# A change to a kernel

A Trainium2 kernel in raw Bass. Each change is traced through the code before it is run; then its result is given, and at the end why.

## The inputs

From the reference program:

~~~python
kernel_name = 'mk_lm_tower_d1_tok_ids256_r4_a6a9c9'
~~~

The reference program's inputs, by name, type and shape:

~~~text
x: int32 [4, 512]
L0_tok_emb_table: float32 [50257, 5, 64]
L0_attn_wq: float32 [1024, 64]
L0_attn_wkv: float32 [128, 64]
L0_attn_wo: float32 [64, 1024]
L0_attn_q_norm_w: float32 [64]
L0_attn_k_norm_w: float32 [64]
L0_ffn_sW1: float32 [64, 64]
L0_ffn_sb1: float32 [64]
L0_ffn_sW2: float32 [64, 128]
L0_ffn_sb2: float32 [128]
L0_ffn_sW3: float32 [128, 64]
L0_ffn_sb3: float32 [64]
L0_ffn_eW1: float32 [4, 64, 128]
L0_ffn_eb1: float32 [4, 128]
L0_ffn_eW2: float32 [4, 128, 64]
L0_ffn_eb2: float32 [4, 64]
L0_ffn_eW3: float32 [4, 64, 64]
L0_ffn_eb3: float32 [4, 64]
L0_ffn_gW: float32 [64, 4]
L0_ffn_gb: float32 [4]
~~~

## The kernel

This version passes the check below. Parts that the changes do not touch are left out, as marked.

~~~python
import concourse.bass as bass
import concourse.mybir as mybir
import numpy as np
from contextlib import ExitStack
FP32 = mybir.dt.float32
I32 = mybir.dt.int32
ALU = mybir.AluOpType
ACT = mybir.ActivationFunctionType
AX = mybir.AxisListType
B, S, D = 4, 512, 64
C = 5
H = 16
PAIRS = H // 2
P = 128
TILES = S // P
SLOTS = S // P
WIN = 2 * P
E, EH1, EH2, SH1, SH2 = 4, 128, 64, 64, 128
LN_EPS, RMS_EPS = 1e-5, 1.1920929e-07
def _columns(parts):
    at, where = 0, {}
    for name, width in parts:
        where[name] = (at, width)
        at += width
    return where, at
EARLY, EARLY_W = _columns([("ident", P), ("cos", TILES * D), ("sin", TILES * D), ("qn", D), ("kn", D), ("ident2", D)])
LATE, LATE_W = _columns([("wo", PAIRS * D), ("eW2", E * EH2), ("sW3", D), ("eW3", 2 * P), ("eb1", E),
                         ("eb2", 2), ("sb2", 1), ("sb1", 1), ("eb3", E * D), ("sb3", D), ("before", E * E)])
W64, W64_W = _columns([("wq", H * D), ("wkv", 2 * D), ("sW1", SH1), ("eW1", E * EH1), ("sW2", SH2), ("gW", E)])
NORM = {what: i for i, what in enumerate([("x", 0), ("x", 1), ("x", 2), ("f", 0), ("x", 3), ("f", 1), ("f", 2),
                                          ("f", 3)])}
def build(nc, tok, table, early_d, late_d, w64_d, gb_d, out):
    with ExitStack() as ctx:
        def sb(name, shape, dt=FP32):
            return ctx.enter_context(nc.sbuf_tensor(name, shape, dt))
        def sem(name):
            return ctx.enter_context(nc.semaphore(name))
        idx = sb("idx", [P, B * SLOTS], I32)
        emb = sb("emb", [P, B, 2 * SLOTS, C * D])
        early = sb("early", [P, EARLY_W])
        late = sb("late", [P, LATE_W])
        w64 = sb("w64", [D + 1, W64_W])
        ones = sb("ones", [P, D])
        gs = sb("gs", [P, D])
        shift = sb("shift", [P, 2])
        h = sb("h", [P, B, SLOTS, D])
        xc = sb("xc", [P, SLOTS, D])
        sq = sb("sq", [P, SLOTS, D])
        xn = sb("xn", [P, SLOTS, D])
        stat = sb("stat", [P, 8, SLOTS])
        xT = sb("xT", [D, S])
        fxT = sb("fxT", [D + 1, S])
        kq = sb("kq", [P, 4, TILES, D])
        kstat = sb("kstat", [P, 5, TILES])
        ktok = sb("ktok", [P, TILES, 2, D])
        kst = [sb(f"kst{i}", [P, 2, S]) for i in range(2)]
        v = [sb(f"v{i}", [P, TILES, D]) for i in range(2)]
        qsq = [sb(f"qsq{i}", [P, H, D]) for i in range(2)]
        qstat = [sb(f"qstat{i}", [P, 5, H]) for i in range(2)]
        qn = sb("qn", [P, TILES, H, D])
        qcos = sb("qcos", [P, H * D])
        qsin = sb("qsin", [P, H * D])
        qs = [sb(f"qs{i}", [P, TILES, H, D]) for i in range(2)]
        qst = [sb(f"qst{i}", [P, S]) for i in range(2)]
        pT = [sb(f"pT{i}", [P, 2, 4 * WIN - P]) for i in range(2)]
        pS = [sb(f"pS{i}", [P, 2, TILES - 1, P]) for i in range(2)]
        oT = sb("oT", [P, PAIRS, S])
        r0 = sb("r0", [P, S])
        nw = sb("nw", [P, S])
        def reuse(b, at, width):
            return emb[:, b, :, :].rearrange("p k c -> p (k c)")[:, at:at + width]
        yT = reuse(0, 0, S)
        hs1 = reuse(0, 0, S)[0:SH1, :]
        hs2 = reuse(0, S, S)
        he2 = reuse(0, 2 * S, 2 * S).rearrange("p (i s) -> p i s", s=S)
        gcmp = reuse(0, 4 * S, 3 * SLOTS * E * E).rearrange("p (i j e f) -> p i j e f", i=3, j=SLOTS, e=E)
        wb = reuse(1, 0, SLOTS * E * D).rearrange("p (j e d) -> p j e d", e=E, d=D)
        base = reuse(1, SLOTS * E * D, 5 * SLOTS * D).rearrange("p (i j d) -> p i j d", i=5, d=D)
        he1 = reuse(2, 0, E * S).rearrange("p (e s) -> p e s", s=S)
        fsum = reuse(2, E * S, 2 * SLOTS * D).rearrange("p (i j d) -> p i j d", i=2, d=D)
        eo2 = sb("eo2", [P, SLOTS, E, D])
        ge = sb("ge", [P, 8, SLOTS, E])
        gw = [sb(f"gw{i}", [P, SLOTS, E]) for i in range(2)]
        gst = sb("gst", [P, 6, SLOTS])
        bank = [ctx.enter_context(nc.psum_tensor(f"bank{i}", [P, 512], FP32)) for i in range(8)]
        QP0, QP1, QT, OP, DN = bank[0], bank[1], bank[2], bank[6], bank[7]
        SC = bank[3:5]
        def ffn_bank(f, stage):
            if f == B - 1:
                return bank[{"T": 0, "G": 2, "F0": 3, "F1": 4, "F2": 5, "F3": 6, "F4": 7,
                             "S0": 0, "S1": 2, "S2": 3, "L1": 4, "L2": 5, "L0": 6}[stage]]
            return {"F3": QP1, "S0": QP0, "S2": QP1, "L2": QP1}.get(stage, bank[5])
        def y_banks(b):
            return (QT, QP0) if b == B - 1 else (QP1, QP1)
        def k_bank(b):
            return bank[3] if b == 0 else QP0
        def unit(b, t, half):
            return TILES * half + t if b == 0 else 2 * TILES * b + 2 * t + half
        def turns(b, t=TILES - 1):
            return TILES * b + t + 1
        def q_bank(b, t, half):
            if b == 0:
                return bank[([3, 4, 5, 6] if half == 0 else [0, 1, 7, 5])[t]]
            return (QP0, QP1)[half]
        def ec(name):
            o, w = EARLY[name]
            return early[:, o:o + w]
        def lc(name, rows=P):
            o, w = LATE[name]
            return late[0:rows, o:o + w]
        def wc(name, rows=D):
            o, w = W64[name]
            return w64[0:rows, o:o + w]
        ident = ec("ident")
        s_idx = sem("s_idx")
        s_halo0 = [sem(f"s_halo0_{b}") for b in range(B)]
        s_h0 = sem("s_h0")
        s_emb = [sem(f"s_emb{b}") for b in range(B)]
        s_halo = [sem(f"s_halo{b}") for b in range(B)]
        s_early = sem("s_early")
        s_late = sem("s_late")
        s_w64 = sem("s_w64")
        s_ones = sem("s_ones")
        s_warm = sem("s_warm")
        s_shift = sem("s_shift")
        s_xn = sem("s_xn")
        s_xTp = sem("s_xTp")
        s_xT = sem("s_xT")
        s_fxT = sem("s_fxT")
        s_kv = sem("s_kv")
        s_kv_read = sem("s_kv_read")
        s_kn = sem("s_kn")
        s_krot = sem("s_krot")
        s_ktok = sem("s_ktok")
        s_kp = sem("s_kp")
        s_kst = sem("s_kst")
        s_q = sem("s_q")
        s_qsq = sem("s_qsq")
        s_qs = sem("s_qs")
        s_qcos = sem("s_qcos")
        s_qr = sem("s_qr")
        s_qt = sem("s_qt")
        s_qst = sem("s_qst")
        s_sc = sem("s_sc")
        s_p = sem("s_p")
        s_pv = sem("s_pv")
        s_m = sem("s_m")
        s_ps = sem("s_ps")
        s_ln = sem("s_ln")
        s_r0 = sem("s_r0")
        s_qsum = sem("s_qsum")
        s_oT = sem("s_oT")
        s_yTp = sem("s_yTp")
        s_yT = sem("s_yT")
        s_y = sem("s_y")
        s_h = sem("s_h")
        s_f1 = sem("s_f1")
        s_f1r = sem("s_f1r")
        s_f2 = sem("s_f2")
        s_f2r = sem("s_f2r")
        s_g = sem("s_g")
        s_gc = sem("s_gc")
        s_gx = sem("s_gx")
        s_ge = sem("s_ge")
        s_gp = sem("s_gp")
        s_gw = sem("s_gw")
        s_gwt = sem("s_gwt")
        s_base = sem("s_base")
        s_f3 = sem("s_f3")
        s_l3 = sem("s_l3")
        s_fin = sem("s_fin")
        s_out = sem("s_out")
        s_dve = sem("s_dve")
        s_sum = sem("s_sum")
        s_log = sem("s_log")
        s_root = sem("s_root")
        block = ctx.enter_context(nc.Block())
        HALVES = [[(0, 0, WIN), (1, WIN, WIN)], [(2, 0, WIN), (3, WIN, P)]]
        HALF_W = [2 * WIN, WIN + P]
        @block.sync
        def _(sp):
            sp.dma_start(idx[:, :], tok).then_inc(s_idx, 16)
            for b in range(B):
                sp.dma_start(emb[P - 1:P, b, SLOTS:, :],
                             table[0:1, :].unsqueeze(1).broadcast_to([1, SLOTS, C * D])).then_inc(s_halo0[b], 16)
                sp.wait_ge(s_emb[b], 16 * SLOTS)
                sp.dma_start(emb[0:P - 1, b, SLOTS:, :], emb[1:P, b, 0:SLOTS, :]).then_inc(s_halo[b], 16)
                if b == 0:
                    sp.dma_start(w64[0:D, :], w64_d).then_inc(s_w64, 16)
                    sp.dma_start(w64[D:D + 1, W64["gW"][0]:W64["gW"][0] + E], gb_d).then_inc(s_w64, 16)
# ... lines 191 to 196 left out
        def _(pool):
# ... lines 198 to 202 left out
            for b in range(B):
                for j in range(SLOTS):
                    pool.indirect_dma_start(
                        out=emb[:, b, j, :], out_offset=None, in_=table,
                        in_offset=bass.IndirectOffsetOnAxis(ap=idx[:, b * SLOTS + j:b * SLOTS + j + 1], axis=0),
                    ).then_inc(s_emb[b], 16)
            def strided(first, step, count):
                return bass.AP(tensor=first.tensor, offset=first.offset,
                               ap=[first.ap[0], [step, count], first.ap[-1]])
            def mask(n):
                own = pT[n % 2][:, :, 0:(TILES - 1) * WIN].rearrange("p h (t w) -> p h t w", w=WIN)
                for hh in range(2):
# ... lines 215 to 225 left out
                    nxt = strided(pT[n % 2][:, hh, WIN:WIN + P], WIN, TILES - 1)
                    pool.tensor_tensor(pS[n % 2][:, hh], nxt, own[:, hh, :, P:WIN], ALU.add).then_inc(s_ps, 1)
                    pool.wait_ge(s_ps, 2 * n + hh + 1)
            def base_steps(f, steps):
# ... lines 230 to 232 left out
                for i in steps:
                    if i == 0:
# ... lines 235 to 237 left out
                        pool.tensor_tensor(wb[:, :, :, :], weight, b3, ALU.mult).then_inc(s_base, 1)
                    else:
                        x, y = [(wb[:, :, 0, :], wb[:, :, 1, :]), (wb[:, :, 2, :], wb[:, :, 3, :]),
                                (base[:, 0], base[:, 1]), (base[:, 2], sb3), (base[:, 3], h[:, f, :, :])][i - 1]
                        pool.tensor_tensor(base[:, i - 1], x, y, ALU.add).then_inc(s_base, 1)
                    pool.wait_ge(s_base, 6 * f + i + 1)
            def key_stack(b):
# ... lines 245 to 247 left out
                steps = [4 * b]
                def step(ins):
                    steps[0] += 1
                    ins.then_inc(s_krot, 1)
                    pool.wait_ge(s_krot, steps[0])
                cos = ec("cos").rearrange("p (t d) -> p t d", d=D)
                sin = ec("sin").rearrange("p (t d) -> p t d", d=D)
                step(pool.tensor_tensor(kq[:, 0], kq[:, 1], cos, ALU.mult))
                for e in range(2):
                    step(pool.tensor_tensor(kq[:, 2, :, e::2], kq[:, 1, :, 1 - e::2], sin[:, :, e::2], ALU.mult))
                step(pool.tensor_tensor(kq[:, 3], kq[:, 0], kq[:, 2], ALU.add))
                for a in range(2):
                    pool.tensor_tensor(ktok[:, :, a, :], kq[:, 3], gs[:, :].unsqueeze(1).broadcast_to([P, TILES, D]),
                                       ALU.mult).then_inc(s_ktok, 1)
                    pool.wait_ge(s_ktok, 2 * b + a + 1)
            def query_cos(b, t):
                pool.wait_ge(s_qs, unit(b, t, 1) + 1)
                pool.wait_ge(s_qr, turns(b, t) - 1)
                cos = ec("cos")[:, t * D:(t + 1) * D].unsqueeze(1).broadcast_to([P, H, D])
                pool.tensor_tensor(qcos[:, :].rearrange("p (h d) -> p h d", d=D), qn[:, t], cos,
                                   ALU.mult).then_inc(s_qcos, 1)
                pool.wait_ge(s_qcos, TILES * (b - 1) + t + 1)
            def embed(b):
                pool.wait_ge(s_emb[b], 16 * SLOTS)
                pool.wait_ge(s_halo[b], 16)
                pool.wait_ge(s_halo0[b], 16)
                part = lambda i: emb[:, b, i:i + SLOTS, i * D:(i + 1) * D]
                for i in range(1, C):
                    pool.tensor_tensor(h[:, b, :, :], part(0) if i == 1 else h[:, b, :, :], part(i),
                                       ALU.add).then_inc(s_h0, 1)
                    pool.wait_ge(s_h0, (b - 1) * (C - 1) + i)
            embed(1)
            key_stack(0)
            for b in range(B):
                for p in range(PAIRS):
                    mask(b * PAIRS + p)
                    if p == 2 and b + 1 < B:
                        key_stack(b + 1)
                    elif 3 <= p <= 6 and b + 1 < B:
                        query_cos(b + 1, p - 3)
                    if p == 6 and b + 2 < B:
                        embed(b + 2)
                    if p == PAIRS - 1 and b:
                        base_steps(b - 1, range(0, 1))
                    elif p == 0 and b >= 2:
                        base_steps(b - 2, range(1, 6))
            base_steps(B - 2, range(1, 6))
            base_steps(B - 1, range(0, 6))
        @block.scalar
        def _(act):
            act.dma_start(early[:, :], early_d).then_inc(s_early, 16)
            def keep_xT(b):
                act.wait_ge(s_xTp, NORM["x", b] + 1)
                src = QP0[0:D, :].rearrange("d (j p) -> d p j", j=SLOTS)
                act.activation(xT[:, :].rearrange("d (p j) -> d p j", j=SLOTS), src, ACT.Copy).then_inc(s_xT, 1)
            def keep_fxT(f):
                act.wait_ge(s_xTp, NORM["f", f] + 1)
                if f == 0:
                    act.wait_ge(s_ones, 2)
                    act.wait_ge(s_late, 16)
                else:
                    act.wait_ge(s_f1, (E + 1) * f)
                act.activation(fxT[0:D, :], ffn_bank(f, "T")[0:D, :], ACT.Copy).then_inc(s_fxT, 1)
            def relu_first(f, i):
                act.wait_ge(s_f1, (E + 1) * f + i + 1)
                if f:
                    act.wait_ge(s_f2, 3 * f)
                if i == 0:
                    act.wait_ge(s_y, f + 1)
                dst = hs1[:, :] if i == 0 else he1[:, i - 1, :]
                rows = SH1 if i == 0 else EH1
                act.activation(dst, ffn_bank(f, f"F{i}")[0:rows, :], ACT.Relu,
                               bias=lc("sb1", SH1) if i == 0 else lc("eb1")[:, i - 1:i]).then_inc(s_f1r, 1)
            def relu_second(f, i):
                act.wait_ge(s_f2, 3 * f + i + 1)
                if f:
                    act.wait_ge(s_f3, 3 * f)
                act.activation(hs2[:, :] if i == 0 else he2[:, i - 1, :], ffn_bank(f, f"S{i}")[:, :], ACT.Relu,
                               bias=lc("sb2") if i == 0 else lc("eb2")[:, i - 1:i]).then_inc(s_f2r, 1)
            def gate_exp(f):
                act.wait_ge(s_gx, f + 1)
                act.activation(ge[:, 1], ge[:, 0], ACT.Exp).then_inc(s_ge, 1)
            def weight_exp(f):
                act.wait_ge(s_gp, f + 1)
                act.activation(ge[:, 4], ge[:, 3], ACT.Exp).then_inc(s_gw, 1)
            def ffn_middle(f, slot):
                if f >= 0:
                    if slot == 6:
                        relu_first(f, 1)
                    elif slot == 7:
                        relu_first(f, 4)
                        relu_second(f, 0)
            def ffn_end(f, slot):
                if f >= 0:
                    if slot == 4:
                        keep_fxT(f)
                    elif slot == 5:
                        relu_first(f, 0)
                        gate_exp(f)
                    elif slot == 6:
                        weight_exp(f)
                        relu_first(f, 2)
                        relu_first(f, 3)
                    elif slot == 7:
                        relu_second(f, 1)
                        relu_second(f, 2)
            def square_q(b, t, halves=(0, 1)):
                for i in halves:
                    n = unit(b, t, i)
                    act.wait_ge(s_q, n + 1)
                    if b == 0 and t >= 2:
                        act.wait_ge(s_qsum, n - 1)
                    elif b:
                        act.wait_ge(s_qsum, 2 * TILES * b if t < 2 else unit(b, t - 1, 0))
                    act.activation(qsq[t % 2][:, 8 * i:8 * i + 8, :],
                                   q_bank(b, t, i)[:, :].rearrange("p (h d) -> p h d", d=D),
                                   ACT.Square).then_inc(s_qsq, 1)
            def keep_qst(n):
                act.wait_ge(s_qt, n + 1)
                if n >= 2:
                    act.wait_ge(s_sc, 4 * (n - 1))
                act.activation(qst[n % 2][:, :], QT[:, :], ACT.Copy).then_inc(s_qst, 1)
            def keep_kst(b):
                act.wait_ge(s_kp, b + 1)
                for a in range(2):
                    rows = slice(D * a, D * a + D)
                    act.activation(kst[b % 2][rows, a, :], k_bank(b)[rows, :], ACT.Copy).then_inc(s_kst, 1)
            roots = [0]
            def root(st):
                roots[0] += 1
                act.wait_ge(s_sum, roots[0])
                act.activation(st[:, 3, :], st[:, 1, :], ACT.Ln).then_inc(s_log, 1)
                act.wait_ge(s_log, roots[0])
                act.activation(st[:, 2, :], st[:, 3, :], ACT.Exp, scale=-0.5).then_inc(s_root, 1)
            def inverse_roots(b, slot):
                if slot == 3 and b >= 2:
                    root(stat)
                if b == 1 and slot == 0:
                    root(qstat[0][:, :, 8:16])
                    root(qstat[1][:, :, 8:16])
                if slot == 7 and b + 1 < B:
                    root(stat)
                if b < B:
                    if slot == 1:
                        root(kstat)
                    elif 3 <= slot <= 6:
                        root(qstat[(slot - 3) % 2])
            def end(b, slot):
                if b < B:
                    if slot == 0:
                        keep_xT(b)
                    elif slot == 6:
                        keep_kst(b)
                    if 2 <= slot <= 5:
                        square_q(b, slot - 2)
            def near_reciprocal(n):
                act.wait_ge(s_pv, n + 1)
                if n:
                    act.wait_ge(s_oT, n)
                act.activation(r0[:, :], DN[:, :], ACT.Ln).then_inc(s_ln, 1)
                act.wait_ge(s_ln, n + 1)
                act.activation(r0[:, :], r0[:, :], ACT.Exp, scale=-1.0).then_inc(s_r0, 1)
            def keep_yT(b):
                act.wait_ge(s_yTp, b + 1)
                if b > 1:
                    act.wait_ge(s_f2, 3 * (b - 2) + 1)
                act.activation(yT[:, :], y_banks(b)[0][:, :], ACT.Copy).then_inc(s_yT, 1)
            root(stat)
            keep_xT(0)
            root(kstat)
            square_q(0, 0, (0,))
            for t in range(TILES):
                if t + 1 < TILES:
                    square_q(0, t + 1, (0,))
                root(qstat[t % 2][:, :, 0:8])
            keep_kst(0)
            square_q(0, 0, (1,))
            square_q(0, 1, (1,))
            keep_qst(0)
            root(stat)
            root(qstat[0][:, :, 8:16])
            root(qstat[1][:, :, 8:16])
            act.wait_ge(s_shift, 1)
            def exps(n, hh):
                for half in range(2):
                    u = 4 * n + 2 * hh + half
                    act.wait_ge(s_sc, u + 1)
                    w = HALF_W[half]
                    act.activation(pT[n % 2][:, hh, 2 * WIN * half:2 * WIN * half + w],
                                   SC[u % 2][:, 0:w], ACT.Exp, bias=shift[:, 1:2]).then_inc(s_p, 1)
            for b in range(B):
                for p in range(PAIRS):
                    n = b * PAIRS + p
                    if n >= 2:
                        act.wait_ge(s_pv, n - 1)
                    exps(n, 0)
                    if n + 1 < B * PAIRS and p < PAIRS - 1:
                        keep_qst(n + 1)
                    if n == 0:
                        square_q(0, 2, (1,))
                        square_q(0, 3, (1,))
                    if p == 1 and b:
                        keep_yT(b - 1)
                    ffn_middle(b - 1, p)
                    exps(n, 1)
                    inverse_roots(b + 1, p)
                    if n:
                        near_reciprocal(n - 1)
                    if n + 1 < B * PAIRS and p == PAIRS - 1:
                        keep_qst(n + 1)
                    end(b + 1, p)
                    ffn_end(b - 1, p)
            near_reciprocal(B * PAIRS - 1)
            keep_yT(B - 1)
            f = B - 1
            root(stat)
            keep_fxT(f)
            relu_first(f, 0)
# ... lines 466 to 475 left out
        def _(dve):
            links, roots = [0], [0]
            def link(ins):
                links[0] += 1
                ins.then_inc(s_dve, 1)
                dve.wait_ge(s_dve, links[0])
            def ask_root(ins):
                roots[0] += 1
                ins.then_inc(s_sum, 1)
                return roots[0]
            def spread(x, n):
                return x.unsqueeze(2).broadcast_to([P, x.shape[-1], n])
            def centre(src):
                link(dve.reduce_sum(stat[:, 5, :], src, AX.X))
                link(dve.tensor_scalar(stat[:, 6, :], stat[:, 5, :], 1.0 / D, None, ALU.mult))
                link(dve.tensor_tensor(xc[:, :, :], src, spread(stat[:, 6, :], D), ALU.subtract))
            def deviation():
                link(dve.tensor_tensor(sq[:, :, :], xc[:, :, :], xc[:, :, :], ALU.mult))
                link(dve.reduce_sum(stat[:, 0, :], sq[:, :, :], AX.X))
                return ask_root(dve.tensor_scalar(stat[:, 1, :], stat[:, 0, :], D * LN_EPS, None, ALU.add))
            def refine(asked, st):
                dve.wait_ge(s_root, asked)
                link(dve.tensor_tensor(st[:, 0, :], st[:, 2, :], st[:, 2, :], ALU.mult))
                link(dve.tensor_tensor(st[:, 0, :], st[:, 0, :], st[:, 1, :], ALU.mult))
                link(dve.scalar_tensor_tensor(st[:, 4, :], st[:, 0, :], 3.0, st[:, 2, :], ALU.subtract, ALU.mult))
            def norm_scale(asked, n):
                refine(asked, stat)
                if n:
                    dve.wait_ge(s_xTp, n)
                dve.scalar_tensor_tensor(xn[:, :, :], xc[:, :, :], -0.5 * float(D) ** 0.5, spread(stat[:, 4, :], D),
                                         ALU.mult, ALU.mult).then_inc(s_xn, 1)
            def embed(b):
                if b:
                    dve.wait_ge(s_h0, b * (C - 1))
                    centre(h[:, b, :, :])
                    return deviation()
                dve.wait_ge(s_emb[b], 16 * SLOTS)
                dve.wait_ge(s_halo[b], 16)
                dve.wait_ge(s_halo0[b], 16)
                rows = emb[:, b, :, :].rearrange("p k c -> p (k c)")
                shifted = bass.AP(tensor=rows.tensor, offset=rows.offset,
                                  ap=[rows.ap[0], [C * D, SLOTS], [1, D], [C * D + D, C]])
                link(dve.reduce_sum(h[:, b, :, :], shifted, AX.X))
                centre(h[:, b, :, :])
                return deviation()
            def key_sums(b):
                dve.wait_ge(s_kv, b + 1)
                kv = QP0[:, :].rearrange("p (t c) -> p t c", c=2 * D)
                if b:
                    dve.wait_ge(s_ktok, 2 * b)
                if b >= 2:
                    dve.wait_ge(s_pv, (b - 1) * PAIRS)
                dve.tensor_copy(v[b % 2][:, :, :], kv[:, :, D:2 * D]).then_inc(s_kv_read, 1)
                ins = dve.tensor_copy(kq[:, 0], kv[:, :, 0:D])
                ins.then_inc(s_kv_read, 1)
                dve.wait_ge(s_kv_read, 2 * b + 2)
                link(dve.tensor_tensor(kq[:, 1], kq[:, 0], kq[:, 0], ALU.mult))
                link(dve.reduce_sum(kstat[:, 0, :], kq[:, 1], AX.X))
                return ask_root(dve.tensor_scalar(kstat[:, 1, :], kstat[:, 0, :], D * RMS_EPS, None, ALU.add))
            def key_norm(asked, b):
                refine(asked, kstat)
                dve.scalar_tensor_tensor(kq[:, 1], kq[:, 0], -0.5, spread(kstat[:, 4, :], D),
                                         ALU.mult, ALU.mult).then_inc(s_kn, 1)
            def query_sums(b, t, halves=(0, 1)):
                n = unit(b, t, halves[-1])
                heads = slice(8 * halves[0], 8 * halves[-1] + 8)
                q = qstat[t % 2][:, :, heads]
                dve.wait_ge(s_qsq, n + 1)
                ins = dve.reduce_sum(q[:, 0, :], qsq[t % 2][:, heads, :], AX.X)
                ins.then_inc(s_qsum, len(halves))
                dve.wait_ge(s_qsum, n + 1)
                return ask_root(dve.tensor_scalar(q[:, 1, :], q[:, 0, :], D * RMS_EPS, None, ALU.add))
            def query_scale(asked, b, t, halves=(0, 1)):
                refine(asked, qstat[t % 2][:, :, 8 * halves[0]:8 * halves[-1] + 8])
                for i in halves:
                    dve.scalar_tensor_tensor(qn[:, t, 8 * i:8 * i + 8, :],
                                             q_bank(b, t, i)[:, :].rearrange("p (h d) -> p h d", d=D), -0.5,
                                             spread(qstat[t % 2][:, 4, 8 * i:8 * i + 8], D),
                                             ALU.mult, ALU.mult).then_inc(s_qs, 1)
            def note(ins):
                links[0] += 1
                return ins.then_inc(s_dve, 1)
            def query_sin(b, tiles, heads):
                dve.wait_ge(s_qs, unit(b, tiles.stop - 1, (heads.stop - 1) // 8) + 1)
                src, nt, nh = qn[:, tiles, heads, :], tiles.stop - tiles.start, heads.stop - heads.start
                sin = ec("sin").rearrange("p (t d) -> p t d", d=D)[:, tiles, :].unsqueeze(2)
                before = turns(b, tiles.start) - 1 if b else heads.start // 4
                if before:
                    dve.wait_ge(s_qr, before)
                dst = qsin[:, 0:nt * nh * D].rearrange("p (t h d) -> p t h d", h=nh, d=D)
                for e in range(2):
                    note(dve.tensor_tensor(dst[:, :, :, e::2], src[:, :, :, 1 - e::2],
                                           sin[:, :, :, e::2].broadcast_to([P, nt, nh, D // 2]), ALU.mult))
            def query_turn(b, tiles, heads):
                src, nt, nh = qn[:, tiles, heads, :], tiles.stop - tiles.start, heads.stop - heads.start
                both = [x[:, 0:nt * nh * D].rearrange("p (t h d) -> p t h d", h=nh, d=D) for x in (qcos, qsin)]
                if b == 0:
                    cos = ec("cos").rearrange("p (t d) -> p t d", d=D)[:, tiles, :].unsqueeze(2)
                    link(dve.tensor_tensor(both[0], src, cos.broadcast_to([P, nt, nh, D]), ALU.mult))
                else:
                    dve.wait_ge(s_qcos, TILES * (b - 1) + tiles.start + 1)
                    dve.wait_ge(s_dve, links[0])
                if b >= 2:
                    dve.wait_ge(s_qt, (b - 1) * PAIRS)
                dve.tensor_tensor(qs[b % 2][:, tiles, heads, :], both[0], both[1], ALU.add).then_inc(s_qr, 1)
            def turn(b, tiles, heads):
                query_sin(b, tiles, heads)
                query_turn(b, tiles, heads)
            asked = {}
            def middle(b, slot):
                if slot == 7 and b + 1 < B:
                    asked["x"] = embed(b + 1)
                if b < B:
                    if slot == 0:
                        norm_scale(asked["x"], NORM["x", b])
                    elif slot == 1:
                        asked["k"] = key_sums(b)
                    elif slot == 2:
                        key_norm(asked["k"], b)
                    elif 3 <= slot <= 6:
                        t = slot - 3
# ... lines 597 to 600 left out
            def end(b, slot):
                if b < B and slot == 6:
                    query_turn(b, slice(TILES - 1, TILES), slice(0, H))
            before = lc("before").rearrange("p (e f) -> p e f", f=E)
            def gate_max(f):
                dve.wait_ge(s_g, f + 1)
                logits = ffn_bank(f, "G")[:, 0:SLOTS * E].rearrange("p (j e) -> p j e", e=E)
                ins = dve.tensor_copy(ge[:, 7], logits)
                ins.then_inc(s_gc, 1)
                dve.wait_ge(s_gc, f + 1)
                link(dve.reduce_max(gst[:, 0, :], ge[:, 7], AX.X))
                dve.tensor_tensor(ge[:, 0], ge[:, 7], spread(gst[:, 0, :], E), ALU.subtract).then_inc(s_gx, 1)
            def gate_probabilities(f):
                dve.wait_ge(s_ge, f + 1)
                link(dve.reduce_sum(gst[:, 1, :], ge[:, 1], AX.X))
                link(dve.reciprocal(gst[:, 4, :], gst[:, 1, :]))
                link(dve.tensor_tensor(ge[:, 2], ge[:, 1], spread(gst[:, 4, :], E), ALU.mult))
                link(dve.reduce_max(gst[:, 2, :], ge[:, 2], AX.X))
                dve.tensor_tensor(ge[:, 3], ge[:, 2], spread(gst[:, 2, :], E), ALU.subtract).then_inc(s_gp, 1)
                dve.wait_ge(s_gp, f + 1)
            def gate_ranks(f):
                if f == 0:
                    dve.wait_ge(s_late, 16)
                mine = ge[:, 2].unsqueeze(3).broadcast_to([P, SLOTS, E, E])
                other = ge[:, 2].unsqueeze(2).broadcast_to([P, SLOTS, E, E])
                link(dve.tensor_tensor(gcmp[:, 0], other, mine, ALU.is_gt))
                link(dve.tensor_tensor(gcmp[:, 1], other, mine, ALU.is_equal))
                link(dve.tensor_tensor(gcmp[:, 2], gcmp[:, 1], before.unsqueeze(1).broadcast_to([P, SLOTS, E, E]),
                                       ALU.mult))
                link(dve.tensor_tensor(gcmp[:, 1], gcmp[:, 0], gcmp[:, 2], ALU.add))
                link(dve.reduce_sum(ge[:, 5], gcmp[:, 1], AX.X))
                link(dve.tensor_scalar(ge[:, 6], ge[:, 5], 1.5, None, ALU.is_lt))
            def gate_weights(f):
                dve.wait_ge(s_gw, f + 1)
                link(dve.tensor_tensor(ge[:, 5], ge[:, 4], ge[:, 6], ALU.mult))
                link(dve.reduce_sum(gst[:, 3, :], ge[:, 5], AX.X))
                link(dve.reciprocal(gst[:, 5, :], gst[:, 3, :]))
                if f >= 2:
                    dve.wait_ge(s_base, 6 * (f - 1))
                dve.tensor_tensor(gw[f % 2][:, :, :], ge[:, 5], spread(gst[:, 5, :], E), ALU.mult).then_inc(s_gwt, 1)
                dve.wait_ge(s_gwt, f + 1)
            def weigh_experts(f):
                for i in range(2):
                    dve.wait_ge(s_f3, 3 * f + i + 1)
                    ins = dve.tensor_tensor(
                        eo2[:, :, 2 * i:2 * i + 2, :],
                        ffn_bank(f, f"L{i + 1}")[:, :].rearrange("p (j e d) -> p j e d", e=2, d=D),
                        gw[f % 2][:, :, 2 * i:2 * i + 2].unsqueeze(3).broadcast_to([P, SLOTS, 2, D]), ALU.mult)
                    ins.then_inc(s_l3, 1)
                dve.wait_ge(s_l3, 3 * f + 2)
            def finish(f):
                link(dve.reduce_sum(fsum[:, 0], eo2[:, :, :, :].rearrange("p j e d -> p j d e"), AX.X))
                dve.wait_ge(s_f3, 3 * f + 3)
                dve.wait_ge(s_base, 6 * f + 6)
                dve.tensor_tensor(fsum[:, 1], ffn_bank(f, "L0")[:, 0:SLOTS * D].rearrange("p (j d) -> p j d", d=D),
                                  base[:, 4], ALU.add).then_inc(s_l3, 1)
                dve.wait_ge(s_l3, 3 * f + 3)
                dve.tensor_tensor(h[:, f, :, :], fsum[:, 0], fsum[:, 1], ALU.add).then_inc(s_fin, 1)
            def ffn_middle(b, slot):
                f = b - 1 if slot >= 2 else b - 2
                if f >= 0:
                    if slot == 0:
                        weigh_experts(f)
                    elif slot == 3:
                        asked["f"] = deviation()
                    elif slot == 4:
                        norm_scale(asked["f"], NORM["f", f])
                    elif slot == 5:
                        gate_max(f)
# ... lines 670 to 673 left out
            def ffn_end(b, slot):
                f = b - 1 if slot >= 2 else b - 2
                if f >= 0:
                    if slot == 1:
                        finish(f)
                    elif slot == 2:
                        centre(h[:, f, :, :])
                    elif slot == 6:
                        gate_ranks(f)
            def divide(n):
                dve.wait_ge(s_r0, n + 1)
                link(dve.tensor_tensor(nw[:, :], DN[:, :], r0[:, :], ALU.mult))
                link(dve.scalar_tensor_tensor(nw[:, :], nw[:, :], 2.0, r0[:, :], ALU.subtract, ALU.mult))
                b = n // PAIRS
                if b:
                    dve.wait_ge(s_yTp, b)
                dve.scalar_tensor_tensor(oT[:, n % PAIRS, :], OP[:, :], -1.0, nw[:, :],
                                         ALU.mult, ALU.mult).then_inc(s_oT, 1)
            def add_y(b):
                dve.wait_ge(s_y, b + 1)
                dve.tensor_tensor(h[:, b, :, :], h[:, b, :, :],
                                  y_banks(b)[1][:, 0:SLOTS * D].rearrange("p (j d) -> p j d", d=D), ALU.add).then_inc(s_h, 1)
            dve.memset(qst[1][:, :], 1.0).then_inc(s_warm, 1)
            for i in range(2):
# ... lines 698 to 701 left out
            link(dve.tensor_tensor(gs[:, :], ec("qn"), ec("kn"), ALU.mult))
            link(dve.tensor_scalar(gs[:, :], gs[:, :], float(D) ** 0.5, None, ALU.mult))
            link(dve.tensor_scalar(sq[:, 1, :], gs[:, :], -1.0, None, ALU.mult))
            link(dve.tensor_tensor(sq[:, 0, :], gs[:, :], sq[:, 1, :], ALU.max))
            link(dve.reduce_max(shift[:, 0:1], sq[:, 0, :], AX.X))
            link(dve.tensor_scalar(shift[:, 1:2], shift[:, 0:1], -1.0, 80.0, ALU.mult, ALU.add))
            dve.tensor_scalar(shift[:, 1:2], shift[:, 1:2], 0.0, None, ALU.min).then_inc(s_shift, 1)
            key_root = key_sums(0)
            sums = {0: query_sums(0, 0, (0,))}
# ... lines 711 to 715 left out
            turn(0, slice(0, TILES), slice(0, 4))
            asked["x"] = embed(1)
            sums = [query_sums(0, t, (1,)) for t in range(2)]
            for b in range(B):
                for p in range(PAIRS):
                    n = b * PAIRS + p
                    if p == 2 and b:
                        add_y(b - 1)
                    if p >= 3:
# ... lines 725 to 756 left out
        def _(pe):
            def transpose_x(kind, b):
# ... lines 759 to 768 left out
                elif b:
                    pe.wait_ge(s_l3, 3 * b if b < B - 1 else 3 * b - 2)
                dst = QP0 if kind == "x" else ffn_bank(b, "T")
                for j in range(SLOTS):
                    last = pe.transpose(dst[0:D, j * P:(j + 1) * P], xn[:, j, :], ident)
                last.then_inc(s_xTp, 1)
            def project_kv(b):
                pe.wait_ge(s_xT, b + 1)
                pe.wait_ge(s_w64, 32)
                for t in range(TILES):
                    last = pe.matmul(QP0[:, t * 2 * D:(t + 1) * 2 * D], xT[0:D, t * P:(t + 1) * P], wc("wkv"),
                                     start=True, stop=True)
                last.then_inc(s_kv, 1)
            def project_q(b, t, halves=(0, 1)):
                if b and t == 0:
                    pe.wait_ge(s_kv_read, 2 * b + 2)
                    if b >= 2:
                        pe.wait_ge(s_h, b - 1)
                for i in halves:
                    if b:
                        pe.wait_ge(s_qs, unit(b, t, 0))
                    elif i == 1 and t == 0:
                        pe.wait_ge(s_kv_read, 2)
                    elif i == 1 and t == 3:
                        pe.wait_ge(s_qs, 3)
                    pe.matmul(q_bank(b, t, i)[:, :], xT[0:D, t * P:(t + 1) * P], wc("wq")[:, 512 * i:512 * i + 512],
                              start=True, stop=True).then_inc(s_q, 1)
            def transpose_k(b):
                pe.wait_ge(s_ktok, 2 * b + 2)
                if b:
                    pe.wait_ge(s_qs, 2 * TILES * (b + 1))
                else:
                    pe.wait_ge(s_qs, 1)
                for t in range(TILES):
                    last = pe.transpose(k_bank(b)[:, t * P:(t + 1) * P], ktok[:, t].rearrange("p a d -> p (a d)"), ident)
                last.then_inc(s_kp, 1)
            def end(b, slot):
                if b < B:
                    if slot == 0:
                        transpose_x("x", b)
                    elif 2 <= slot <= 5:
                        project_q(b, slot - 2)
                    elif slot == 6:
                        transpose_k(b)
            def transpose_q(n):
                b, p = n // PAIRS, n % PAIRS
                if b == 0 and p % 2 == 0:
                    pe.wait_ge(s_qr, p // 2 + 1)
                elif p == 0:
                    pe.wait_ge(s_qr, turns(b))
                if n:
                    pe.wait_ge(s_qst, n)
                for t in range(TILES):
                    src = qs[b % 2][:, t, 2 * p:2 * p + 2, :].rearrange("p a d -> p (a d)")
                    last = pe.transpose(QT[:, t * P:(t + 1) * P], src, ident)
                last.then_inc(s_qt, 1)
# ... lines 825 to 842 left out
            def weigh(n):
# ... lines 844 to 846 left out
                if n:
                    pe.wait_ge(s_oT, n)
                else:
                    pe.wait_ge(s_qs, 2 * TILES)
                for t in range(TILES):
                    w = WIN if t < TILES - 1 else P
                    for hh in range(2):
                        pe.matmul(OP[D * hh:D * hh + D, t * P:t * P + w], v[n // PAIRS % 2][:, t, :],
# ... lines 855 to 865 left out
            def output_T(b, quads=range(PAIRS // 2)):
                if b == 0:
                    pe.wait_ge(s_late, 16)
                if b < B - 1:
                    pe.wait_ge(s_oT, (b + 1) * PAIRS)
                    if b:
                        pe.wait_ge(s_l3, 3 * b - 1)
                else:
                    pe.wait_ge(s_qst, B * PAIRS)
                bk = y_banks(b)[0]
# ... lines 876 to 884 left out
            def output(b):
                pe.wait_ge(s_yT, b + 1)
                if b == B - 1:
                    pe.wait_ge(s_f2r, 3 * b - 2)
                yv = yT[:, :].rearrange("d (p j) -> d j p", j=SLOTS)
                for j in range(SLOTS):
                    last = pe.matmul(y_banks(b)[1][:, j * D:(j + 1) * D], yv[:, j, :], ec("ident2"),
                                     start=True, stop=True)
                last.then_inc(s_y, 1)
            def keep_warm(bk, data, count):
                for _ in range(count):
                    pe.matmul(bk[0:D, :], ones[:, :], data, start=True, stop=True)
            def gates(f):
                pe.wait_ge(s_fxT, f + 1)
                bk = ffn_bank(f, "G")
                for j in range(SLOTS):
                    last = pe.matmul(bk[:, j * E:(j + 1) * E], fxT[:, j * P:(j + 1) * P], wc("gW", D + 1),
                                     start=True, stop=True)
                last.then_inc(s_g, 1)
            def first(f, i):
                bk = ffn_bank(f, f"F{i}")
                if f < B - 1 and i == 0:
                    pe.wait_ge(s_gc, f + 1)
                elif f < B - 1 and i == 3:
                    pe.wait_ge(s_qs, min(f + 3, B) * 2 * TILES)
                    pe.wait_ge(s_h, f + 1)
# ... lines 911 to 914 left out
                if i == 0:
                    last = pe.matmul(bk[0:SH1, :], wc("sW1"), fxT[0:D, :], start=True, stop=True)
                else:
                    last = pe.matmul(bk[:, :], wc("eW1")[:, (i - 1) * EH1:i * EH1], fxT[0:D, :], start=True, stop=True)
                last.then_inc(s_f1, 1)
            def second(f, i):
                bk = ffn_bank(f, f"S{i}")
                pe.wait_ge(s_f1r, (E + 1) * f + (1, 3, 5)[i])
                if f < B - 1 and i == 0:
                    pe.wait_ge(s_kst, 2 * min(f + 3, B))
                elif f < B - 1 and i == 1:
                    pe.wait_ge(s_f1r, (E + 1) * (f + 1))
                if f == B - 1 and i == 1:
                    pe.wait_ge(s_gc, B)
                if i == 0:
                    last = pe.matmul(bk[:, :], wc("sW2", SH1), hs1[:, :], start=True, stop=True)
                for k in range(2 if i else 0):
                    e = 2 * (i - 1) + k
                    last = pe.matmul(bk[D * k:D * k + D, :], lc("eW2")[:, e * EH2:(e + 1) * EH2],
# ... lines 934 to 1035 left out
def _tables():
    f32 = np.float32
    freqs = np.power(f32(10000.0), (f32(-2.0) * np.arange(D // 2, dtype=f32) / f32(D)).astype(f32)).astype(f32)
    theta = (np.arange(S, dtype=f32)[:, None] * freqs[None, :]).astype(f32)
    cos, sin = np.repeat(np.cos(theta), 2, 1), np.repeat(np.sin(theta), 2, 1)
    sign = np.tile(np.array([-1.0, 1.0], f32), D // 2)
    by_tile = lambda a: a.reshape(TILES, P, D).transpose(1, 0, 2).reshape(P, TILES * D)
    e = np.arange(E)
    return {
        "ident": np.eye(P, dtype=f32), "cos": by_tile(cos), "sin": by_tile(sin * sign), "ident2": np.tile(np.eye(D, dtype=f32), (2, 1)),
        "before": np.tile((e[None, :] < e[:, None]).astype(f32).reshape(1, E * E), (P, 1)),
    }
def _pack(where, width, rows, parts):
    a = np.zeros((rows, width), np.float32)
    for name, part in parts.items():
        o, w = where[name]
        assert part.shape[1] == w, name
        a[:part.shape[0], o:o + w] = part
    return a
def kernel(**inputs):
# ... lines 1056 to 1059 left out
    rows = lambda a: np.tile(a.reshape(1, -1), (P, 1))
# ... lines 1061 to 1081 left out
    aps = [nc.dram_tensor("in_" + n, a.shape, mybir.dt.from_np(a.dtype), kind="ExternalInput").ap()
           for n, a in arrays.items()]
    out = nc.dram_tensor("out_h", (B, S, D), FP32, kind="ExternalOutput").ap()
# ... lines 1085 to 1088 left out
~~~

## The check

Each version is built for the chip and then run in the instruction-level simulator with its race detector on. The run must end, and the outputs must be finite and agree with the reference within bounds. A version can fail by a data race, a semaphore race, a deadlock, NaN or inf, wrong values, a read of memory that it has not written, or a refusal by the build. The simulator fills memory that was never written with NaN and refuses most reads of bytes that still belong to an earlier tile.

## Change 1, to the kernel above

~~~diff
--- before.py
+++ after.py
@@ -55,8 +55,8 @@
         ktok = sb("ktok", [P, TILES, 2, D])
         kst = [sb(f"kst{i}", [P, 2, S]) for i in range(2)]
         v = [sb(f"v{i}", [P, TILES, D]) for i in range(2)]
-        qsq = [sb(f"qsq{i}", [P, H, D]) for i in range(2)]
-        qstat = [sb(f"qstat{i}", [P, 5, H]) for i in range(2)]
+        qsq = sb("qsq", [P, H, D])
+        qstat = [sb(f"qstat{i}", [P, 5, H]) for i in range(TILES)]
         qn = sb("qn", [P, TILES, H, D])
         qcos = sb("qcos", [P, H * D])
         qsin = sb("qsin", [P, H * D])
@@ -148,7 +148,6 @@
         s_ps = sem("s_ps")
         s_ln = sem("s_ln")
         s_r0 = sem("s_r0")
-        s_qsum = sem("s_qsum")
         s_oT = sem("s_oT")
         s_yTp = sem("s_yTp")
         s_yT = sem("s_yT")
@@ -355,13 +354,11 @@
                 for i in halves:
                     n = unit(b, t, i)
                     act.wait_ge(s_q, n + 1)
-                    if b == 0 and t >= 2:
-                        act.wait_ge(s_qsum, n - 1)
-                    elif b:
-                        act.wait_ge(s_qsum, 2 * TILES * b if t < 2 else unit(b, t - 1, 0))
-                    act.activation(qsq[t % 2][:, 8 * i:8 * i + 8, :],
-                                   q_bank(b, t, i)[:, :].rearrange("p (h d) -> p h d", d=D),
-                                   ACT.Square).then_inc(s_qsq, 1)
+                    if n:
+                        act.wait_ge(s_qsq, 8 * n)
+                    for k in range(8):
+                        act.activation(qsq[:, 8 * i + k, :], q_bank(b, t, i)[:, k * D:(k + 1) * D], ACT.Square,
+                                       accum_out=qstat[t][:, 1, 8 * i + k:8 * i + k + 1]).then_inc(s_qsq, 1)
             def keep_qst(n):
                 act.wait_ge(s_qt, n + 1)
                 if n >= 2:
@@ -391,7 +388,7 @@
                     if slot == 1:
                         root(kstat)
                     elif 3 <= slot <= 6:
-                        root(qstat[(slot - 3) % 2])
+                        root(qstat[slot - 3])
             def end(b, slot):
                 if b < B:
                     if slot == 0:
@@ -419,7 +416,7 @@
             for t in range(TILES):
                 if t + 1 < TILES:
                     square_q(0, t + 1, (0,))
-                root(qstat[t % 2][:, :, 0:8])
+                root(qstat[t][:, :, 0:8])
             keep_kst(0)
             square_q(0, 0, (1,))
             square_q(0, 1, (1,))
@@ -537,20 +534,16 @@
                 dve.scalar_tensor_tensor(kq[:, 1], kq[:, 0], -0.5, spread(kstat[:, 4, :], D),
                                          ALU.mult, ALU.mult).then_inc(s_kn, 1)
             def query_sums(b, t, halves=(0, 1)):
-                n = unit(b, t, halves[-1])
                 heads = slice(8 * halves[0], 8 * halves[-1] + 8)
-                q = qstat[t % 2][:, :, heads]
-                dve.wait_ge(s_qsq, n + 1)
-                ins = dve.reduce_sum(q[:, 0, :], qsq[t % 2][:, heads, :], AX.X)
-                ins.then_inc(s_qsum, len(halves))
-                dve.wait_ge(s_qsum, n + 1)
-                return ask_root(dve.tensor_scalar(q[:, 1, :], q[:, 0, :], D * RMS_EPS, None, ALU.add))
+                q = qstat[t][:, :, heads]
+                dve.wait_ge(s_qsq, 8 * unit(b, t, halves[-1]) + 8)
+                return ask_root(dve.tensor_scalar(q[:, 1, :], q[:, 1, :], D * RMS_EPS, None, ALU.add))
             def query_scale(asked, b, t, halves=(0, 1)):
-                refine(asked, qstat[t % 2][:, :, 8 * halves[0]:8 * halves[-1] + 8])
+                refine(asked, qstat[t][:, :, 8 * halves[0]:8 * halves[-1] + 8])
                 for i in halves:
                     dve.scalar_tensor_tensor(qn[:, t, 8 * i:8 * i + 8, :],
                                              q_bank(b, t, i)[:, :].rearrange("p (h d) -> p h d", d=D), -0.5,
-                                             spread(qstat[t % 2][:, 4, 8 * i:8 * i + 8], D),
+                                             spread(qstat[t][:, 4, 8 * i:8 * i + 8], D),
                                              ALU.mult, ALU.mult).then_inc(s_qs, 1)
             def note(ins):
                 links[0] += 1
~~~

### Trace

1. The diff, hunk by hunk.
 - Allocation: `qsq` goes from two tiles to one `[P, H, D]`; `qstat` goes from two tiles to `TILES` = 4.
 - Semaphores: `s_qsum` is removed.
 - `square_q`: the `s_qsum` waits go; `s_qsq >= 8 * n` is new. One Square per half becomes eight, each with `accum_out` into row 1 of `qstat[t]`.
 - `inverse_roots`: the slot 3 to 6 line becomes `root(qstat[slot - 3])`.
 - ACT preamble: `root(qstat[t][:, :, 0:8])`.
 - `query_sums`: no reduction; it waits for `8 * unit + 8`, then adds epsilon to row 1 in place.
 - `query_scale`: indexes `qstat[t]` in place of `qstat[t % 2]`.

2. Space. `qsq` loses one tile of 16*64*4 = 4096 bytes per partition. `qstat` gains two of 5*16*4 = 320 bytes. The total shrinks.

3. Semaphore counts. The ACT order of units for batch 0 is n = 0, 1, 2, 3 (half 0), then 4, 5 before the loop, then 6, 7 at n == 0 of the loop. For b >= 1, `unit` is 8b + 2t + half. Before unit n there have been 8n increments: 0, 8, 16, and 248 before unit 31. The wait `s_qsq >= 8 * n` therefore means that all earlier squares have completed. DVE for unit 0 waits for 8, for unit 6 for 56, for unit 31 for 256. Increments of unit n + 1 cannot start before the count is 8(n + 1), so a later unit cannot fill an earlier wait. The semaphore counts close.

4. Operands. `q_bank(...)[:, k*D:(k+1)*D]` is `[P, 64]` fp32 in PSUM, read by ScalarE, and the output goes to SBUF. The accumulator output is `[P, 1]` fp32. The Trainium skill's page on ScalarE activation tables says that the accumulator output adds the fp32 results along the free dim, and that SBUF or PSUM operands are taken. The eight instructions of a unit write disjoint heads and disjoint columns, so no overlap exists inside a unit. `qsq` is now write-only scratch, and rewriting it in a later unit is ordered by `8 * n`.

5. Could ACT overwrite row 1 of `qstat[t]` for the next batch while DVE `refine` still reads it? For (1, 0), ACT waits `s_q >= 9`. The PE matmul for it waits `s_qs >= unit(1, 0, 0)` = 8. DVE raises `s_qs` in `query_scale` after `refine`, whose steps are linked by waits. All eight batch-0 scales are then complete, so every batch-0 read has ended. For (2, 3, 0) the PE wait is `s_qs >= 22`, past all 16 scales of the first two batches. This closes through `s_qs`, then `s_q`.

6. Is the PSUM bank still safe between ACT and DVE? DVE reads the bank in `query_scale`, after `query_sums` waited for `8 * unit + 8`, that is after all eight Squares have completed. That closes too.

7. Does every `root` name the tile its sums were written to? The roots of batch 0, half 0 are in the preamble: `root(qstat[t][:, :, 0:8])`, t = 0 to 3, tiles 0, 1, 2, 3. These match `query_sums(0, t, (0,))`. For b >= 1, slots 3 to 6 give tiles 0, 1, 2, 3, and `query_sums` uses `qstat[t]` over all heads. These match.

8. Half 1 of batch 0. Preamble: `root(qstat[0][:, :, 8:16])` and `root(qstat[1][:, :, 8:16])` serve tiles 0 and 1, matching `sums = [query_sums(0, t, (1,)) for t in range(2)]`. For tiles 2 and 3 the squares are `square_q(0, 2, (1,))` and `square_q(0, 3, (1,))` at n == 0. They now accumulate into `qstat[2][:, 1, 8:16]` and `qstat[3][:, 1, 8:16]`. The roots that follow them are in `inverse_roots(1, 0)`, at b = 0, p = 0:
`if b == 1 and slot == 0:`
`    root(qstat[0][:, :, 8:16])`
`    root(qstat[1][:, :, 8:16])`
The diff does not touch these lines. Before, tiles 2 and 3 used `qstat[t % 2]`, that is 0 and 1; now they use 2 and 3.

9. Could another line write `qstat[2][:, 2, 8:16]` first? The writers of row 2 are the second activations of `root`. The preamble root of tile 2 covers only heads 0 to 7. The slot-based `root(qstat[2])` first runs in `inverse_roots(1, 5)`, in the loop at p = 5 of batch 0, and waits for batch 1's sums. These come after `s_qs` has reached 8, because PE needs `s_qs >= 8` before `project_q(1, 0)`. So nothing writes those bytes before the batch-0 scale of tile 2.

10. Does DVE really read them? The loop lines that call the scales for tiles 2 and 3, half 1, are left out. But `weigh` waits `s_qs >= 2 * TILES` = 8, and `s_qs` is raised only in `query_scale`, one per half; the printed protocol needs all eight. Such a call runs `refine(asked, qstat[2][:, :, 8:16])`. `root` on the wrong tile still raises `s_root`, so the `asked` count is met and nothing hangs. The first linked instruction then multiplies `st[:, 2, :]` by itself: row 2 of `qstat[2]`, heads 8 to 15, never written and filled with NaN.

11. Could a race come first at the misdirected roots? They read row 1 and rewrite rows 3 and 2 of `qstat[0]` and `qstat[1]`, heads 8 to 15. Each waits for the `s_sum` of tile 2 or 3. Before the change those sums wrote the same tile as 0 and 1, so their place on DVE had to follow the earlier refines; the calls themselves are left out. If so, the rewrite follows the read by a completed wait chain. No unordered access is shown.

12. Weighing. Counts, bank ordering and row-1 reuse across batches close. The two roots at `b == 1 and slot == 0` stayed on tiles 0 and 1, while their sums and scales moved to tiles 2 and 3. On every schedule DVE reads a reciprocal root nobody has written. NaN would follow into `qn`, but the first event is the read of unwritten bytes. The forecast is a failure by an unwritten read, with NaN as the nearest alternative.

Verdict before the run: it reads memory that it has not written, or goes out of bounds (chance of passing: 3 in 100).

### Result

The version read memory that it had not written, or went out of bounds.

~~~text
RuntimeError: Attempt to read data for sbuf tensor qstat2 (id: 31) accessed memory that's uninitialized
~~~

## Trying a fix

Step 8 of the trace found this fault. The message's `qstat2` is the tile of t = 2, whose heads 8 to 15 get no reciprocal root because the `b == 1 and slot == 0` roots still name tiles 0 and 1. Those two lines alone must name tiles 2 and 3.

~~~diff
--- before.py
+++ after.py
@@ -381,6 +381,6 @@
                     root(stat)
                 if b == 1 and slot == 0:
-                    root(qstat[0][:, :, 8:16])
-                    root(qstat[1][:, :, 8:16])
+                    root(qstat[2][:, :, 8:16])
+                    root(qstat[3][:, :, 8:16])
                 if slot == 7 and b + 1 < B:
                     root(stat)
~~~

Tiles 2 and 3 now get rows 3 and 2 of heads 8 to 15 before their `refine` reads row 2, and every other root already names its own tile. Counts and space stay as they were. The remaining risk is a fault the first one hid: a left-out line that still uses `s_qsum` or `t % 2`, or an unordered rewrite of `qsq` or row 1. The waits on `s_qsq` and `s_qs` appear to close those. Chance of passing: 88 in 100.

The patched version passed the check.

The run confirms that naming tiles 2 and 3 in the two literal root lines is enough in the simulator; the patched version was not run on a chip. The patch cures the fault: the roots now write the rows that `refine` reads. It gives up nothing of the change, adds no wait, and no other printed root needs mending. The forecast's left-out lines were an open risk, and the pass shows no fault there.

## Why change 1 failed

Most reads need an earlier write of the same bytes, and a semaphore count does not say which tile its producer wrote. The rule comes from the code, and from the check's refusal of unwritten reads. In the passing kernel, `t % 2` sent t = 2 and t = 3 to `qstat[0]` and `qstat[1]`, so the two root lines were right.

A chip would be harmed too (not run): by the code, leftover SBUF bytes would enter, through `refine`, the query scale for 8 heads of tiles 2 and 3 in batch 0.

The trace in hindsight. Step 8 decided it, by matching the two unedited root lines to the new tile indices; step 9 excluded another writer of row 2 and step 10 followed the read to `refine`. Steps 8 and 9 hold. Step 10 rested partly on left-out DVE loop lines, and step 11 guessed from them that the misdirected roots follow the earlier refines. The run stopped at the unwritten read; the patched version passed, so the accumulator form and the counts of steps 3 to 6 held in the simulator.

To carry over. When the number of tiles in a rotating buffer changes, check every use with a literal index, not only those with `% 2`: a producer left on the old tile can still satisfy the semaphore count while the consumer reads unwritten or stale bytes.
